# A change to a kernel

A Trainium2 kernel in raw Bass. Each change is traced through the code before it is run; then its result is given, and at the end why.

## The inputs

The reference program's inputs, by name, type and shape:

~~~text
x: float32 [16, 128, 256]
ctx_1024: float32 [16, 128, 256]
g_xattn: float32 [1]
g_ffn: float32 [1]
L0_xattn_ln_g: float32 [256]
L0_xattn_ln_b: float32 [256]
L0_xattn_cln_g: float32 [256]
L0_xattn_cln_b: float32 [256]
L0_xattn_Wq: float32 [256, 1024]
L0_xattn_Wkv: float32 [256, 128]
L0_xattn_Wo: float32 [1024, 256]
L0_xattn_Wff1: float32 [256, 2048]
L0_xattn_Wff2: float32 [1024, 256]
L0_ffn_gate_w: float32 [8, 256]
L0_ffn_up_w: float32 [8, 256, 256]
L0_ffn_up_b: float32 [8, 256]
L0_ffn_down_w: float32 [8, 256, 256]
L0_ffn_down_b: float32 [8, 256]
L0_ffn_sh_up_w: float32 [256, 256]
L0_ffn_sh_up_b: float32 [256]
L0_ffn_sh_down_w: float32 [256, 256]
L0_ffn_sh_down_b: float32 [256]
~~~

## The kernel

This version passes the check below. Parts that the changes do not touch are left out, as marked.

~~~python
from contextlib import ExitStack
import numpy as np
import concourse.bass as bass
from concourse import mybir
F32 = mybir.dt.float32
F32R = mybir.dt.float32r
I32 = mybir.dt.int32
ALU = mybir.AluOpType
ACT = mybir.ActivationFunctionType
AX = mybir.AxisListType
P = 128
NB, D = 16, 256
H, DH = 16, 64
FF = 1024
NE, HID = 8, 256
KT = D // P
NG = NB // 2
GT = 2 * P
NU = 8
# ... lines 20 to 30 left out
MIX_LAST = [n for n in MIX_MID if n not in ["TXc", "TXx"] + NEXT] + ["RK"]
def mix_index(name, g, first, last):
    if g is None:
# ... lines 34 to 40 left out
def mix_bank(name, g, first, last):
    if g is None or first:
        return mix_index(name, g, first, last) % 3
    return (len(MIX_PRO) + len(MIX_FIRST) + (MIX_LAST if last else MIX_MID).index(name)) % 3
CHUNKS_A = ["wkv", "wq0", "wq1", "ff1_0", "ff2_0", "wo_0", "ff1_1", "ff1_2", "ff2_1", "wo_1", "ff1_3"]
# ... lines 46 to 49 left out
NCA = len(CHUNKS_A)
NPOS = NE + 1
STEPS = 4
ST = 4 * P
TPS = ST // P
TILES = 2 * NB + NE - 1
WINDOW = 4
NWIN = (TILES + 1) // WINDOW
SHIFT = 3
assert (TILES - 3) % WINDOW == 0
NTOK = NB * P
REGION = NTOK + P
PAD_ROW = NE * REGION
NPAD = NE - 1
# ... lines 64 to 70 stand in the diff
NUSE = 10
RING = 8
def program(nc, x, ctx_in, g_xattn, g_ffn, ln_g, ln_b, cln_g, cln_b, Wq, Wkv, Wo, Wff1, Wff2,
            gate_w, up_w, up_b, down_w, down_b, sh_up_w, sh_up_b, sh_down_w, sh_down_b, out):
    stack = ExitStack()
    with stack:
        def sb(name, shape, dt=F32):
            return stack.enter_context(nc.sbuf_tensor(name, shape, dt))
        def sem(name):
            return stack.enter_context(nc.semaphore(name))
# ... lines 81 to 92 left out
        ones, before = gate_t[:, 4 * NE:4 * NE + P], gate_t[:, 4 * NE + P:4 * NE + 2 * P]
# ... lines 94 to 97 left out
        NROW = 4 + NE + 1 + NE
# ... lines 99 to 101 left out
        xs = sb("xs", [P, NB, D])
# ... lines 103 to 117 left out
        rows, dbrow = all_rows[0:NROW, :], all_rows[32:32 + NE + 1, :]
# ... lines 119 to 161 left out
        def pairs(rows, k):
            return rows[:, :, D:ROW].rearrange("p t (e k) -> p t e k", k=2)[:, :, :, k:k + 1].rearrange(
                "p t e k -> p t (e k)")
        tokens, tokens_last = [pairs(rows, 0).bitcast(I32) for rows in (xrow, xrow_last)]
# ... lines 166 to 170 left out
        window = consts[0:1, 272:272 + NWIN].bitcast(I32)
        tile_row = consts[0:1, 288:288 + 40].bitcast(I32)
        turn_f = consts[0:1, 336:336 + TILES + 2]
        turn = turn_f.bitcast(I32)
        iota_tile = consts[0:1, 384:384 + NTAB]
        upto = consts[0:1, 428:428 + NE * NE].rearrange("p (e f) -> p e f", e=NE)
        start_at = consts[0:1, 492:492 + NE].bitcast(I32)
# ... lines 178 to 185 stand in the diff
        upto_n = flat_ct[0:1, 0:NE * NE].rearrange("p (e f) -> p e f", e=NE)
# ... lines 187 to 193 stand in the diff
        hf = xn.rearrange("p a n -> p (a n)").rearrange("p (m n) -> p m n", m=KT)
        slot_rows = nc.dram_tensor("slot_rows", (IDLE_ROW + 4 * P, ROW), F32).ap()
# ... lines 196 to 209 left out
        chunk_split_done = [sem(f"chunk_split_done{n}") for n in range(NCA)]
        ring_hi_done = sem("ring_hi_done")
        ring_ready = sem("ring_ready")
# ... lines 213 to 269 left out
        shared_brow_in = sem("shared_brow_in")
        brow_in = sem("brow_in")
        tables_done = sem("tables_done")
# ... lines 273 to 284 left out
        up_filled = sem("up_filled")
        silu_done = sem("silu_done")
# ... lines 287 to 294 stand in the diff
                i = n % NSTAGE
                return (stage[:, i, :] if i < 2 else spare[:, 0:1024] if i == 2 else slow_stage), i
            i = (0, 1, 3, 0, 1, 3, 2, 0, 1)[n - NCA]
            return (stage[:, i, :] if i < 2 else pr.rearrange("p s h n -> p (s h n)") if i == 2
                    else slow_stage), i
        def tile_loop(eng, step):
            for t in range(-2, WINDOW + 2):
                step(t, t % 4, None)
            with eng.Fori(1, (TILES - 3) // WINDOW - 1) as i:
                for j in range(WINDOW):
                    step(i * WINDOW + (2 + j), (2 + j) % 4, (i, j))
            for t in range(TILES - 1 - WINDOW, TILES + 2):
                step(t, t % 4, None)
        def runs(t):
            return not isinstance(t, int) or 0 <= t < TILES
# ... lines 310 to 319 left out
        def expert_split(c):
            dst = shared if c == 0 else experts[:, (c - 1) * 2048:c * 2048].rearrange("p (m k n) -> p m k n", m=4, k=KT)
            return buffer(NCA + c)[0].rearrange("p (m k n) -> p m k n", m=2, k=KT), dst
        def chunk_loads(n):
            s, _ = buffer(n)
            if n >= NCA:
                c = n - NCA
# ... lines 327 to 344 left out
            eng.wait_ge(stage_full[buffer(n)[1]], stage_value(n))
        def split(eng, n):
# ... lines 347 to 352 stand in the diff
        def _(sp):
            def load_x(g):
                sp.dma_start(xs[:, 2 * g:2 * g + 2, :], x[2 * g:2 * g + 2].rearrange("b p d -> p b d")
                             ).then_inc(x_in[g], 16)
            def load_ctx(g):
                if g > 0:
                    sp.wait_ge(cnorm_done, g)
                sp.dma_start(ct[:, :, :], ctx_in[2 * g:2 * g + 2].rearrange("b p d -> p b d")
                             ).then_inc(ctx_loaded, 16)
            def load_chunk(n):
                buf = buffer(n)[1]
                before = [m for m in range(n) if buffer(m)[1] == buf]
                if before:
                    split(sp, before[-1])
                for dst, src in chunk_loads(n):
                    sp.dma_start(dst, src).then_inc(stage_full[buf], 16)
            load_ctx(0)
            load_x(0)
            for n in range(NCA):
# ... lines 372 to 377 left out
            sp.wait_ge(bias_split, 2)
            for a in range(2):
                for at, r in ((0, slice(5, 5 + NE)), (NE, slice(33, 33 + NE)), (2 * NE, slice(32, 33))):
                    sp.dma_start(bias_rows[a, at:at + r.stop - r.start],
                                 xmT[a][r, 0, (NB - 2) * P:NB * P].bitcast(F32)).then_inc(bias_stored, 16)
            load_ctx(2)
            for c in range(3):
                load_chunk(NCA + c)
            for g in range(3, NG):
                load_ctx(g)
            sp.wait_ge(bias_stored, 16 * 6)
            sp.wait_ge(mix_filled, mix_index("V", NG - 2, False, False) + 1)
            for a in range(2):
                sp.dma_start(shared_brow[a:a + 1, :].bitcast(F32), bias_rows[a, 2 * NE:2 * NE + 1]
                             ).then_inc(shared_brow_in, 16)
            sp.wait_ge(pad_done, 3)
            sp.wait_ge(starts_done, 1)
            for e in range(NE):
                first = sp.value_load(start_at[0:1, e:e + 1], min_val=0, max_val=PAD_ROW - AHEAD)
                sp.dma_start(slot_rows[bass.ds(first, AHEAD)].rearrange("(a p) n -> p a n", p=P),
                             pad_row.unsqueeze(1).broadcast_to((P, AHEAD // P, ROW))).then_inc(pads_stored, 16)
            pads = slot_rows[PAD_ROW:IDLE_ROW].rearrange("(a p) n -> p a n", p=P)
            sp.dma_start(pads[:, :, 0:D], pad_row[:, 0:D].unsqueeze(1).broadcast_to((P, NPAD, D))).then_inc(pads_stored, 16)
            for k in range(NPAD):
                sp.dma_start(pads[:, k, D:ROW], pad_pairs[k % 3].rearrange("p e k -> p (e k)")).then_inc(pads_stored, 16)
            for c in range(3, 6):
                load_chunk(NCA + c)
            sp.wait_ge(pT_filled, NG * NU)
            load_chunk(NCA + 6)
            load_chunk(NCA + 7)
            sp.wait_ge(wo_done, NG * NU)
            for a in range(2):
# ... lines 410 to 419 stand in the diff
                sp.dma_start(rows_g[:, slot_of, :], by_tile[bass.ds(unit, 1), :, 0:D].rearrange("a p n -> p (a n)")
                             ).then_inc(gathered[slot_of], 16)
                sp.dma_start(meta[:, bass.ds(t, 1), :].rearrange("p a n -> p (a n)"),
                             pairs_by_tile[bass.ds(unit, 1), :, bass.ds(packed & (NE - 1), 1), :].rearrange("a p e k -> p (a e k)")
# ... lines 424 to 436 stand in the diff
            with sp.Fori(1, (TILES - 3) // WINDOW) as i:
# ... lines 438 to 444 stand in the diff
            pool.wait_ge(ident_done, 1)
# ... lines 446 to 452 left out
            pool.iota(taken, [[REGION, NE]], base=0, channel_multiplier=0, allow_small_or_imprecise_dtypes=True)
# ... lines 454 to 461 left out
            def split_lo(n):
                src, hi, lo = chunk_split(n)
                pool.wait_ge(chunk_hi_done, n)
                pool.tensor_tensor(lo, src, hi.bitcast(F32), ALU.subtract).then_inc(chunk_split_done[n], 1)
            def transposed_lo(dst, count, ready):
                pool.wait_ge(tfh_done, count)
                pool.tensor_tensor(dst[1][:, :, :], tf[:, :, :], dst[0][:, :, :].bitcast(F32), ALU.subtract
                                   ).then_inc(ready, 1)
            def expert_lo(c):
                src, dst = expert_split(c)
                pool.wait_ge(ring_hi_done, c + 1)
                for m in range(2):
                    done = pool.tensor_tensor(dst[:, 2 * m + 1], src[:, m], dst[:, 2 * m].bitcast(F32), ALU.subtract)
                done.then_inc(ring_ready, 1)
            def send(rows, k):
                pool.indirect_dma_start(slot_rows[:, :], bass.IndirectOffsetOnAxis(ap=slot[:, k:k + 1], axis=0),
                                        rows[:, k // 2, :], None).then_inc(routed, 16)
            def iteration(g, first=False, last=False):
                for s in range(NU):
                    u = g * NU + s
                    pool.wait_ge(rden_done, u + 1)
                    pool.tensor_tensor(pr[:, s % 2], pr[:, s % 2],
                                       rden[:, s % 2, :].unsqueeze(2).broadcast_to((P, 4, P)),
                                       ALU.mult).then_inc(probs_ready, 1)
                    pool.wait_ge(uh_done, u + 1)
                    pool.tensor_tensor(uT[1][:, s % 2, :], uf[:, :], uT[0][:, s % 2, :].bitcast(F32),
                                       ALU.subtract).then_inc(u_ready, 1)
# ... lines 489 to 495 left out
                    if s == 5 and not first:
                        pool.wait_ge(routed, g * 64)
                        pool.tensor_tensor(tokens, tokens, token_step.unsqueeze(2).broadcast_to((P, 2, NE)), ALU.add
# ... lines 499 to 501 left out
                    if s == 2 and last:
# ... lines 503 to 513 left out
                        pool.iota(iota_tile, [[1, NTAB]], base=0, channel_multiplier=0, allow_small_or_imprecise_dtypes=True)
                        pool.iota(tokens_last, [[P, 2], [0, NE]], base=NTOK, channel_multiplier=1).then_inc(pad_done, 1)
# ... lines 516 to 525 stand in the diff
                if not last:
# ... lines 527 to 535 left out
            with pool.Fori(1, NG - 1) as g:
# ... lines 537 to 543 stand in the diff
            pool.wait_ge(token_done, NG + 1)
# ... lines 545 to 548 left out
                pool.dma_start(out[0, r, :], pad_row[r, 0:D]).then_inc(y_added[i], 16)
# ... lines 550 to 556 stand in the diff
                    due = pool.value_load(turn[0:1, t:t + 1], min_val=0, max_val=16)
# ... lines 558 to 568 left out
                pool.indirect_dma_start(out_rows, bass.IndirectOffsetOnAxis(ap=meta[:, t, 0:1].bitcast(I32), axis=0),
                                        ys[:, at:at + D], None, compute_op=ALU.add).then_inc(y_added[t % 4], 16)
# ... lines 571 to 573 left out
        def _(act):
            for i, v in enumerate((ln_g, ln_b, cln_g, cln_b, sh_up_b)):
                act.dma_start(rows[i:i + 1, :], v.rearrange("(a n) -> a n", a=1)).then_inc(rows_in, 16)
            act.dma_start(rows[5:5 + NE, :], up_b).then_inc(rows_in, 16)
            act.dma_start(rows[5 + NE:NROW, :], gate_w).then_inc(rows_in, 16)
            for i, v in enumerate((g_xattn, g_ffn)):
                act.dma_start(gates_in[:, i:i + 1], v.rearrange("(a n) -> a n", a=1).broadcast_to((P, 1))
# ... lines 581 to 584 left out
            def keys_hi(g, first, last):
                b = mix_ps[mix_bank("K", g, first, last)]
                act.wait_ge(mix_filled, mix_index("K", g, first, last) + 1)
                if g is not None:
# ... lines 589 to 614 left out
            def iteration(g, first=False, last=False):
                for s in range(NU + 2):
# ... lines 617 to 635 left out
                    if s == NU and not last:
                        transposed_hi("TXx", g, first, last, xnT[0])
# ... lines 638 to 649 left out
                    if s == 5 and not first:
# ... lines 651 to 658 stand in the diff
                        act.wait_ge(mix_filled, mix_index("X1T", g, first, last) + 1)
# ... lines 660 to 671 left out
            def second_exp(g):
                act.wait_ge(gap_done, g + 1)
                act.activation(second, gap, ACT.Exp).then_inc(gexp_done, 1)
            def expert_hi(c):
                src, dst = expert_split(c)
                landed(act, NCA + c)
                act.activation(dst[:, 0::2], src, ACT.Copy).then_inc(ring_hi_done, 1)
# ... lines 679 to 687 left out
            transposed_hi("TXx", None, False, False, xnT[0])
# ... lines 689 to 700 left out
            def hidden_hi(step):
                for m in range(KT):
                    act.wait_ge(up_filled, step * KT + m + 1)
                    if step > 0:
                        act.wait_ge(h_ready, step * KT + m - KT + 1)
                    act.activation(hf[:, m, :], up_ps[2 * (step % 2) + m][:, :], ACT.Silu, bias=cols[:, m, 4:5]
# ... lines 707 to 728 stand in the diff
            def tile_step(t, c, loop):
                if runs(t):
                    act.wait_ge(tile_up_filled, t + 1)
                    if not (isinstance(t, int) and t < 2):
# ... lines 733 to 737 left out
                if runs(t - 1):
                    act.wait_ge(hT_filled, t)
                    if not (isinstance(t, int) and t < 3):
# ... lines 741 to 745 left out
        def _(dve):
            def norm_step(call, k, lo, hi, g_ctx, g_x, g_x1, after):
# ... lines 748 to 753 left out
                if k < 3:
                    tiles = [None if g_ctx is None else [ct[:, i, :] for i in range(2)],
                             None if g_x is None else x_tiles(g_x), None if g_x1 is None else x_tiles(g_x1)][k]
# ... lines 757 to 821 left out
            def values_lo(g, first, last, gn):
                b = mix_ps[mix_bank("V", g, first, last)]
                dve.wait_ge(vh_done, gn + 1)
                dve.tensor_tensor(vv[1][:, :, DH:2 * DH], turned_values(b), vv[0][:, :, DH:2 * DH].bitcast(F32),
                                  ALU.subtract).then_inc(mix_freed, 1)
            def queries_lo(pair, g, first, last, gn):
                b = mix_ps[mix_bank(f"QP{pair}", g, first, last)]
                dve.wait_ge(qh_done, gn * 4 + (pair + 1))
                dve.tensor_tensor(q[1][:, 2 * pair:2 * pair + 2, :], halves(b, 2),
                                  q[0][:, 2 * pair:2 * pair + 2, :].bitcast(F32), ALU.subtract).then_inc(mix_freed, 1)
            def early_lo(n):
                src, hi, lo = chunk_split(n)
                dve.wait_ge(chunk_hi_done, n)
                dve.tensor_tensor(lo, src, hi.bitcast(F32), ALU.subtract).then_inc(chunk_split_done[n], 1)
# ... lines 836 to 855 left out
            for i, (name, dst, ready) in enumerate((("TXc", cnT, cnT_ready), ("TXx", xnT, xnT_ready))):
                transposed(name, None, False, False, 0)
                dve.wait_ge(tfh_done, i + 1)
                dve.tensor_tensor(dst[1], tf[:, :, :], dst[0].bitcast(F32), ALU.subtract).then_inc(ready, 1)
# ... lines 860 to 868 left out
            dve.tensor_tensor(gw_t[:, 1], gate_cols, gw_t[:, 0].bitcast(F32), ALU.subtract).then_inc(gw_done, 1)
# ... lines 870 to 882 left out
            def x1_lo(g, b):
                at = bass.ds(g * GT, GT)
                dve.wait_ge(xmh_done, g + 1)
                return dve.tensor_tensor(xmT[1][:, :, at], halves(b, KT), xmT[0][:, :, at].bitcast(F32), ALU.subtract)
            def iteration(g, first=False, last=False):
# ... lines 888 to 890 left out
                def small_steps(count):
                    nonlocal at_step
                    for at_step in range(at_step, at_step + count):
                        norm_step(call, at_step, lo, hi, None if last else g + 1, None if last else g + 1,
                                  None if first else g - 1, (xnorm_done, g + 1))
                    at_step += 1
                for s in range(NU + 2):
                    u = g * NU + s
                    if s < NU:
# ... lines 900 to 902 left out
                        dve.tensor_reduce(nmax[:, s % 2, :], halves(sc_ps[s % 2], 4), AX.X, ALU.max, negate=True
                                          ).then_inc(nmax_done, 1)
                    if s == 0 and not first:
# ... lines 906 to 909 left out
                        small_steps(2)
# ... lines 911 to 913 left out
                        norm_apply(call, x_tiles(g + 1), xn[:, 0:2, :], 2, xnorm_done)
# ... lines 915 to 930 stand in the diff
                        take_logits(g - 1, mix_ps[mix_bank("GL", g, first, last)]).then_inc(mix_freed, 1)
# ... lines 932 to 946 left out
                    if 1 <= s <= NU:
                        dve.wait_ge(pTh_done, u)
                        dve.tensor_tensor(pT[1][:, :], t_ps[:, :], pT[0][:, :].bitcast(F32), ALU.subtract
# ... lines 950 to 955 left out
                    if s < NU:
                        b = mix_ps[mix_bank(f"FF{s}", g, first, last)]
                        dve.wait_ge(tanh_done, u + 1)
                        dve.scalar_tensor_tensor(u1[:, :], th[:, :], 1.0, b[:, GT:2 * GT], ALU.add, ALU.mult
                                                 ).then_inc(u1_done, 1)
                        if s in (1, 2, 3):
                            small_steps(1)
# ... lines 963 to 967 left out
                        dve.scalar_tensor_tensor(uf[:, :], b[:, 0:GT], 0.5, u1[:, :], ALU.mult, ALU.mult
# ... lines 969 to 973 left out
                        choice_total(g - 1)
# ... lines 975 to 990 stand in the diff
                        transposed("TXx", g, first, last, g + 1)
# ... lines 992 to 1006 left out
                queries_lo(0, g, first, last, g + 1)
                if not first:
                    slot_sums(g - 1)
                queries_lo(1, g, first, last, g + 1)
# ... lines 1011 to 1019 left out
            def best_experts(n):
                dve.wait_ge(route_step, n * ROUTE_STEPS + 1)
                dve.tensor_tensor(gap, top[:, :, 1], top[:, :, 0], ALU.subtract).then_inc(gap_done, 1)
# ... lines 1023 to 1033 left out
            def choose(n):
                dve.wait_ge(route_step, n * ROUTE_STEPS + 4)
                dve.tensor_tensor(chosen[:, 0:2 * NE].rearrange("p (t e) -> p t e", t=2), hot[:, :, 0, :], hot[:, :, 1, :],
                                  ALU.add).then_inc(chosen_done, 1)
            def choice_total(n):
                dve.wait_ge(gexp_done, n + 1)
                dve.tensor_scalar(total, second, 1.0, 1e-20, ALU.add, ALU.add).then_inc(route_step, 1)
# ... lines 1041 to 1048 left out
            def weight_parts(n):
                dve.wait_ge(route_step, n * ROUTE_STEPS + 7)
                dve.tensor_tensor(weight8, weight.unsqueeze(3).broadcast_to((P, 2, 2, NE)), hot, ALU.mult
                                  ).then_inc(route_step, 1)
            def weight_sums(n, rows):
                dve.wait_ge(route_step, n * ROUTE_STEPS + 8)
                dve.tensor_tensor(pairs(rows, 1), weight8[:, :, 0, :], weight8[:, :, 1, :], ALU.add)
            def token_ranks(b):
                dve.tensor_tensor(rank, b[:, 0:2 * NE].rearrange("p (t e) -> p t e", t=2),
                                  taken.unsqueeze(1).broadcast_to((P, 2, NE)), ALU.add)
                return dve.tensor_copy(added, b[:, 2 * NE:3 * NE])
            def slot_parts(n):
                dve.tensor_tensor(taken, taken, added, ALU.add)
                dve.tensor_tensor(slots8, rank.unsqueeze(2).broadcast_to((P, 2, 2, NE)), hot, ALU.mult
                                  ).then_inc(route_step, 1)
            def slot_sums(n):
                dve.wait_ge(route_step, n * ROUTE_STEPS + 9)
                dve.tensor_reduce(slot_f, slots8, AX.X, ALU.add).then_inc(route_step, 1)
# ... lines 1067 to 1069 left out
            def residual(g):
                dve.wait_ge(wo_done, g * NU + NU)
                at = xs[:, bass.ds(g * 2, 2), :]
                dve.scalar_tensor_tensor(at, halves(out_ps, 2), gates[:, 0:1], at, ALU.mult, ALU.add
# ... lines 1074 to 1077 left out
            for g in range(2, NG):
                dve.wait_ge(x_in[g], 16)
# ... lines 1080 to 1087 stand in the diff
            def add_shared(j):
# ... lines 1089 to 1095 stand in the diff
            links = 0
            def link(ins):
                nonlocal links
                links += 1
                ins.then_inc(table_step, 1)
                dve.wait_ge(table_step, links)
            def tables():
                link(dve.tensor_scalar(count_i.bitcast(I32), taken[0:1, :], P - 1.0, None, ALU.add))
# ... lines 1104 to 1152 stand in the diff
            expert_numbers(g)
            hot_choices(g)
# ... lines 1155 to 1161 left out
            token_ranks(gl[:, GT + 2 * NE:]).then_inc(dn_freed, 1)
            dve.wait_ge(dn_freed, USE_GL + 1)
            slot_parts(g)
            slot_sums(g)
# ... lines 1166 to 1189 stand in the diff
                                      hsT[0][(c + 1) % 2][:, :, :].bitcast(F32), ALU.subtract).then_inc(hT_ready, 1)
                if runs(t - 2):
                    dve.wait_ge(tile_down_filled, t - 1)
                    b = (c + 2) % 4
                    if isinstance(t, int):
# ... lines 1195 to 1198 left out
                        elif n == RING // 2 - 1:
                            dve.wait_ge(ring_ready, NPOS)
                    else:
                        i, j = loop
                        weight = meta[:, bass.ds(i * WINDOW + j, 1), 1:2].rearrange("p a n -> p (a n)")
                        y_at = bass.ds(dve.snap((i & 1) * (WINDOW * D) + j * D), D)
                        dve.wait_ge(y_added[j], i * 16)
                    dve.tensor_scalar(ys[:, y_at], bank[6 + c % 2][:, 0:D], weight, None, ALU.mult).then_inc(y_copied, 1)
            tile_loop(dve, tile_step)
        @block.tensor
        def _(pe):
# ... lines 1210 to 1213 left out
            def mix(name, g, first, last):
                n = mix_index(name, g, first, last)
                if not (isinstance(n, int) and n < 3):
# ... lines 1217 to 1224 left out
            def norm_T(name, g, first, last, gn):
                b = mix(name, g, first, last)
                isx = name == "TXx"
                pe.wait_ge(xnorm_done if isx else cnorm_done, gn + 1)
                transposes(b, xn[:, 0:2] if isx else xn[:, 2:4]).then_inc(mix_filled, 1)
# ... lines 1230 to 1252 left out
            def logits(b, g):
                for k in range(KT):
                    done = matmul3(b[:, 0:GT], [w[k] for w in gw],
                                   [t[:, k, bass.ds(g * GT, GT)] for t in xmT], k == 0, k == KT - 1)
                return done
# ... lines 1258 to 1292 left out
            def iteration(g, first=False, last=False):
# ... lines 1294 to 1296 left out
                for s in range(NU + 2):
# ... lines 1298 to 1315 left out
                    if s == 6 and not last:
                        norm_T("TXc", g, first, last, g + 1)
# ... lines 1318 to 1334 left out
                    if s == 5 and not first:
                        gl = mix("GL", g, first, last)
                        pe.wait_ge(gw_done, 2)
                        pe.wait_ge(mix_freed, mix_index("X1T", g, first, last) + 1)
                        logits(gl, g - 1).then_inc(mix_filled, 1)
                    if s == 0:
# ... lines 1341 to 1348 stand in the diff
                        count_choices(mix("RK", g, first, last)[:, GT:], g - 1).then_inc(ranks_filled, 1)
                    if s == NU:
# ... lines 1351 to 1372 left out
                        done.then_inc(ff2_done, 1)
# ... lines 1374 to 1379 stand in the diff
                values(g, first, last, g + 1)
                queries(0, g, first, last, g + 1)
# ... lines 1382 to 1385 left out
            for k in range(KT):
                done = pe.transpose(bank[0][:, k * NROW:(k + 1) * NROW], rows[:, k * P:(k + 1) * P],
# ... lines 1388 to 1391 left out
            norm_T("TXc", None, False, False, 0)
            norm_T("TXx", None, False, False, 0)
            split(pe, 0)
            keys(None, False, False, 0)
            values(None, False, False, 0)
            split(pe, 1)
            split(pe, 2)
# ... lines 1399 to 1404 left out
            def down_bank(use):
                if use >= 4:
                    pe.wait_ge(dn_freed, use - 3)
                return dn_ps[use % 4]
            def add_bias(b, row):
                pe.matmul(b, pick, shared_brow if row is None else brow[:, bass.ds(row, D)], start=True, stop=False,
# ... lines 1411 to 1419 left out
            def shared_down(j, halves_of=(0, 1)):
                pe.wait_ge(h_ready, KT * j + KT)
                for pair in halves_of:
                    b = down_bank(USE_DOWN[j] + pair)
                    for i in range(2):
                        t = 2 * pair + i
                        add_bias(b[:, i * D:(i + 1) * D], None)
                        for k in range(KT):
                            done = matmul3(b[:, i * D:(i + 1) * D], [hh[:, j % 2, a, k, t * P:(t + 1) * P] for a in range(2)],
                                           [shared[:, 2 + a, k, 0:D] for a in range(2)], False, k == KT - 1)
                    done.then_inc(dn_filled, 1)
# ... lines 1431 to 1434 left out
            split(pe, NCA)
# ... lines 1436 to 1440 left out
            shared_up(2)
# ... lines 1442 to 1458 stand in the diff
            def tile_step(t, c, loop):
# ... lines 1460 to 1467 stand in the diff
                if loop is None and t == -2:
                    pe.wait_ge(silu_done, KT * (TPS - 1))
                if loop is None and t == 1:
                    pe.wait_ge(dn_freed, NUSE)
                if t == 0 if loop is None and t < WINDOW else k == 0:
                    w = loop[0] if loop else max(t - 2, 0) // WINDOW
                    experts_of = pe.value_load(window[0:1, bass.ds(w, 1)])
# ... lines 1475 to 1480 stand in the diff
                        done = matmul3(b, [x[:, c % 2, kt, :] for x in xg], [expert_w(e)(a, kt, 0, HID) for a in range(2)],
                                       False, kt == KT - 1)
                    done.then_inc(tile_up_filled, 1)
                if runs(t + 2):
                    g = (c + 2) % 4
                    pe.wait_ge(gathered[g], loop[0] * 32 + 64 if loop else 32 * ((t + 2) // 4 + 1))
# ... lines 1487 to 1496 left out
                if runs(t - 2):
                    e = pe.snap((experts_of >> (SHIFT * k)) & (NE - 1))
                    b = bank[6 + c % 2][:, 0:D]
                    pe.wait_ge(hT_ready, t - 1)
                    if not (isinstance(t, int) and t < 4):
# ... lines 1502 to 1525 left out
~~~

## The check

Each version is built for the chip and then run in the instruction-level simulator with its race detector on. The run must end, and the outputs must be finite and agree with the reference within bounds. A version can fail by a data race, a semaphore race, a deadlock, NaN or inf, wrong values, a read of memory that it has not written, or a refusal by the build. The simulator fills memory that was never written with NaN and refuses most reads of bytes that still belong to an earlier tile.

## Change 1, to the kernel above

~~~diff
--- before.py
+++ after.py
@@ -64,7 +64,7 @@
 IDLE_ROW = PAD_ROW + NPAD * P
 ROW = D + 2 * NE
 AHEAD = 2 * GT + P
-NTAB = 44
+NTAB = 40
 ROUTE_STEPS = 10
 USE_X1T, USE_GL = 0, 1
 USE_DOWN = [2, 4, 6, 8]
@@ -178,8 +178,9 @@
         meta = th[:, 0:2 * TILES].rearrange("p (t n) -> p t n", n=2)
         flat_ct = ct.rearrange("p a n -> p (a n)")
         tile_cmp = flat_ct[0:1, 0:NTAB * NE].rearrange("p (t e) -> p t e", e=NE)
-        tile_e, tile_start, tile_unit = [flat_ct[0:1, 352 + NTAB * i:352 + NTAB * (i + 1)] for i in range(3)]
-        tile_new = tile_start
+        tile_e, tile_sum, tile_m = [flat_ct[0:1, 352 + NTAB * i:352 + NTAB * (i + 1)] for i in range(3)]
+        tile_new = tile_sum
+        past = flat_ct[0:1, 472:480]
         ntiles, ends = flat_ct[0:1, 484:492], flat_ct[0:1, 492:500]
         pack = flat_ct[0:1, 500:500 + NWIN]
         count_i, count_t = slots8[0:1, 0, 0, :], slots8[0:1, 0, 1, :]
@@ -187,7 +188,6 @@
         xg = kz
         hs = ct
         hsT = [wkv, odd_h]
-        tile_m = flat_ct[0:1, 0:NTAB]
         pad_pairs = [flat_ct[:, 2 * NE * i:2 * NE * (i + 1)].rearrange("p (e k) -> p e k", k=2) for i in range(3)]
         ys = norm_probs.rearrange("p a n -> p (a n)")
         hh = q_t.rearrange("p a m n -> p (a m n)").rearrange("p (s a m n) -> p s a m n", s=2, a=2, m=KT)
@@ -287,8 +287,10 @@
         hh_done = sem("hh_done")
         h_ready = sem("h_ready")
         dn_filled = sem("dn_filled")
+        gl_filled = sem("gl_filled")
         dn_freed = sem("dn_freed")
         written = sem("written")
+        stored = sem("stored")
         block = stack.enter_context(nc.Block())
         def buffer(n):
             if n < NCA:
@@ -347,6 +349,8 @@
             eng.wait_ge(chunk_split_done[n] if n < NCA else ring_ready, 1 if n < NCA else n - NCA + 1)
         def turned_values(b):
             return b[:, 0:2 * P].rearrange("p (i n) -> p i n", i=2)[:, :, DH:P]
+        def tiles_of(rows, j):
+            return rows[2 + TPS * j:2 + TPS * j + TPS].rearrange("b p d -> p b d")
         def halves(bank_ap, two):
             return bank_ap[:, :].rearrange("p (a n) -> p a n", a=two)
         @block.sync
@@ -410,10 +414,6 @@
                 sp.dma_start(brow[a:a + 1, :].bitcast(F32),
                              bias_rows[a, 0:2 * NE].rearrange("(o r) d -> o (r d)", o=1)).then_inc(brow_in, 16)
             load_chunk(NCA + 8)
-            def store_tiles(j):
-                sp.wait_ge(dn_freed, USE_DOWN[j] + 2)
-                sp.dma_start(out[2 + TPS * j:2 + TPS * j + TPS].rearrange("b p d -> p b d"), xs[:, TPS * j:TPS * j + TPS, :]
-                             ).then_inc(written, 16)
             def load_tile(t, slot_of):
                 packed = sp.value_load(tile_row[0:1, bass.ds(t, 1)], min_val=0, max_val=(IDLE_ROW // P) * 16 - 1)
                 unit = sp.snap(packed >> 4)
@@ -424,13 +424,12 @@
                              ).then_inc(gathered[slot_of], 16)
             by_tile = slot_rows.rearrange("(a p) n -> a p n", p=P)
             pairs_by_tile = by_tile[:, :, D:ROW].rearrange("a p (e k) -> a p e k", k=2)
-            store_tiles(0)
+            sp.wait_ge(dn_freed, USE_DOWN[0] + 2)
+            sp.dma_start(tiles_of(out, 0), xs[:, 0:TPS, :]).then_inc(written, 16)
             sp.wait_ge(tables_done, 1)
             sp.wait_ge(routed, 64 * (NG + 1))
             for t in range(4):
                 load_tile(t, t)
-            for j in range(1, TPS):
-                store_tiles(j)
             for t in range(4, 7):
                 sp.wait_ge(gT_filled, t - 3)
                 load_tile(t, t % 4)
@@ -438,7 +437,7 @@
                 for j in range(WINDOW):
                     sp.wait_ge(gT_filled, i * WINDOW + j)
                     load_tile(i * WINDOW + (3 + j), (3 + j) % 4)
-            sp.wait_ge(written, 16 * TPS)
+            sp.wait_ge(written, 16)
         @block.gpsimd
         def _(pool):
             pool.memset(ident[:, :], 0.0).then_inc(ident_done, 1)
@@ -516,10 +515,8 @@
                         pool.wait_ge(pad_done, 2)
                         pool.affine_select(out=upto, in_=upto, compare_op=ALU.is_ge, fill=0.0,
                                            base=0, pattern=[[1, NE], [-1, NE]], channel_multiplier=0).then_inc(pad_done, 1)
-                    if s == 6 and last:
-                        expert_lo(0)
-                    if s == 7 and last:
-                        expert_lo(1)
+                    if s in (5, 6) and last:
+                        expert_lo(s - 5)
                     if first:
                         for n in CHUNK_SLOT.get(s, []):
                             split_lo(n)
@@ -537,7 +534,6 @@
                 iteration(g)
             iteration(NG - 1, last=True)
             expert_lo(2)
-            expert_lo(3)
             pool.wait_ge(pads_stored, 16 * (NE + 1 + NPAD))
             pool.wait_ge(slots_done, NG)
             pool.wait_ge(row_copied, NG)
@@ -550,7 +546,17 @@
             pool.wait_ge(slots_done, NG + 1)
             for k in range(4):
                 send(xrow_last, k)
-            pool.wait_ge(written, 16 * TPS)
+            def store_tiles(j):
+                pool.wait_ge(dn_freed, USE_DOWN[j] + 2)
+                pool.dma_start(tiles_of(out, j), xs[:, TPS * j:TPS * j + TPS, :]).then_inc(stored, 16)
+            expert_lo(5)
+            store_tiles(1)
+            expert_lo(6)
+            store_tiles(2)
+            expert_lo(7)
+            store_tiles(3)
+            pool.wait_ge(written, 16)
+            pool.wait_ge(stored, 16 * (TPS - 1))
             for t in range(TILES):
                 pool.wait_ge(y_copied, t + 1)
                 if t >= 1:
@@ -651,8 +657,8 @@
                         act.wait_ge(x1norm_done, g)
                         act.wait_ge(routed, g * 64)
                         act.activation(xrow[:, :, 0:D], xn[:, 0:2, :], ACT.Copy).then_inc(row_copied, 1)
-                    if s in (5, 6) and last:
-                        expert_hi(s - 5)
+                    if s in (4, 5) and last:
+                        expert_hi(s - 4)
                     if s == 6 and not first:
                         second_exp(g - 1)
                     if s == 4 and not first:
@@ -707,22 +713,22 @@
                                    ).then_inc(silu_done, 1)
                     act.wait_ge(silu_done, step * KT + m + 1)
                     if m == 0 and step >= 2:
-                        act.wait_ge(dn_filled, USE_DOWN[step - 2] + 2)
+                        act.wait_ge(dn_filled, USE_DOWN[step - 2] + 1)
                     act.activation(hh[:, step % 2, 0, m, :], hf[:, m, :], ACT.Copy).then_inc(hh_done, 1)
             expert_hi(2)
             hidden_hi(0)
+            hidden_hi(1)
             expert_hi(3)
             act.wait_ge(dn_filled, USE_X1T + 1)
             act.wait_ge(bias_stored, 16 * 6)
             x1_hi(NG - 1, dn_ps[USE_X1T % 4])
+            hidden_hi(2)
             expert_hi(4)
-            hidden_hi(1)
+            second_exp(NG - 1)
+            hidden_hi(3)
             expert_hi(5)
-            second_exp(NG - 1)
-            hidden_hi(2)
             act.wait_ge(ff2_done, NG * NU)
             expert_hi(6)
-            hidden_hi(3)
             expert_hi(7)
             act.wait_ge(wo_done, NG * NU)
             expert_hi(8)
@@ -915,16 +921,16 @@
                     if s == 7 and not first:
                         choice_inverse(g - 1)
                     if s == 1:
-                        small_steps(4)
-                    elif s in (2, 3):
-                        small_steps(1)
+                        queries_lo(2, g, first, last, g)
+                    if s in (1, 2, 3):
+                        small_steps((2, 2, 1)[s - 1])
                     if s == 1 and last:
                         dve.wait_ge(xnT_ready, NG)
                         dve.tensor_copy(start_at, taken[0:1, :]).then_inc(starts_done, 1)
                     if s >= 2:
                         attended_lo(u - 2)
                     if s in (2, 3):
-                        small_steps(5 - s)
+                        small_steps(s)
                     if s == 5 and not last:
                         norm_apply(call, [ct[:, i, :] for i in range(2)], xn[:, 2:4, :], 0, cnorm_done)
                     if s == 6 and not first:
@@ -975,16 +981,14 @@
                     if s == 7 and not first:
                         dve.wait_ge(routed, g * 64)
                         weight_sums(g - 1, xrow)
-                    if s == 0:
-                        queries_lo(2, g, first, last, g)
                     if s == 2:
                         queries_lo(3, g, first, last, g)
                     if s == 0 and first:
                         dve.wait_ge(ctx_loaded, 32)
                         dve.wait_ge(x_in[1], 16)
                         small_steps(2)
-                    if s == 0:
-                        small_steps(1)
+                    if s == 3:
+                        small_steps(2)
                     if s == 3 and not first:
                         norm_apply(call, x_tiles(g - 1), xn[:, 0:2, :], 4, x1norm_done)
                     if s == NU - 1 and not last:
@@ -1080,8 +1084,8 @@
             with dve.Fori(1, NG - 1) as g:
                 iteration(g)
             iteration(NG - 1, last=True)
-            def hidden_lo(step):
-                for m in range(KT):
+            def hidden_lo(step, ms=(0, 1)):
+                for m in ms:
                     dve.wait_ge(hh_done, step * KT + m + 1)
                     dve.tensor_tensor(hh[:, step % 2, 1, m, :], hf[:, m, :], hh[:, step % 2, 0, m, :].bitcast(F32),
                                       ALU.subtract).then_inc(h_ready, 1)
@@ -1089,7 +1093,7 @@
                 for pair in range(2):
                     use = USE_DOWN[j] + pair
                     at = xs[:, TPS * j + 2 * pair:TPS * j + 2 * pair + 2, :]
-                    dve.wait_ge(dn_filled, use + 1)
+                    dve.wait_ge(dn_filled, use)
                     dve.wait_ge(dn_freed, use)
                     dve.scalar_tensor_tensor(at, halves(dn_ps[use % 4], 2), gates[:, 1:2], at, ALU.mult, ALU.add
                                              ).then_inc(dn_freed, 1)
@@ -1104,49 +1108,54 @@
                 link(dve.tensor_scalar(count_t.bitcast(I32), count_i.bitcast(I32), 7, None, ALU.logical_shift_right))
                 link(dve.scalar_tensor_tensor(ntiles, iota_e[0:1, :], -float(REGION // P), count_t.bitcast(I32),
                                               ALU.mult, ALU.add))
+                dve.tensor_scalar(past, ntiles, -16.0, 16.0 * (REGION // P) + 1.0, ALU.mult, ALU.add)
                 link(dve.tensor_tensor(upto_n, upto, ntiles.unsqueeze(1).broadcast_to((1, NE, NE)), ALU.mult))
                 link(dve.tensor_reduce(ends, upto_n, AX.X, ALU.add))
-                ends_t = ends.unsqueeze(1).broadcast_to((1, NTAB, NE))
-                link(dve.tensor_tensor(tile_cmp, iota_tile.unsqueeze(2).broadcast_to((1, NTAB, NE)), ends_t, ALU.is_ge))
+                link(dve.tensor_tensor(tile_cmp, iota_tile.unsqueeze(2).broadcast_to((1, NTAB, NE)),
+                                       ends.unsqueeze(1).broadcast_to((1, NTAB, NE)), ALU.is_ge))
                 link(dve.tensor_reduce(tile_e, tile_cmp, AX.X, ALU.add))
-                link(dve.tensor_tensor(tile_cmp, tile_cmp, ends_t, ALU.mult))
-                link(dve.scalar_tensor_tensor(tile_unit, tile_e, float(REGION // P), iota_tile, ALU.mult, ALU.add))
-                link(dve.tensor_reduce(tile_start, tile_cmp, AX.X, ALU.max))
-                dve.tensor_scalar(tile_m, tile_e, NE - 1.0, None, ALU.min)
-                link(dve.tensor_tensor(tile_unit, tile_unit, tile_start, ALU.subtract))
-                dve.scalar_tensor_tensor(tile_row[:, 0:40], tile_unit[:, 0:40], 16.0, tile_m[:, 0:40], ALU.mult, ALU.add
-                                         ).then_inc(tables_done, 1)
+                link(dve.tensor_tensor(tile_cmp, tile_cmp, past.unsqueeze(1).broadcast_to((1, NTAB, NE)), ALU.mult))
+                link(dve.tensor_reduce(tile_sum, tile_cmp, AX.X, ALU.add))
+                dve.scalar_tensor_tensor(tile_row, iota_tile, 16.0, tile_sum, ALU.mult, ALU.add).then_inc(tables_done, 1)
+            def window_table():
+                link(dve.tensor_scalar(tile_m, tile_e, NE - 1.0, None, ALU.min))
+                by_window = tile_m.rearrange("p (w k) -> p w k", k=WINDOW)
+                link(dve.tensor_copy(pack, by_window[:, 0:NWIN, 0]))
+                for k in range(1, WINDOW):
+                    link(dve.scalar_tensor_tensor(pack, by_window[:, 0:NWIN, k], float(1 << (SHIFT * k)), pack,
+                                                  ALU.mult, ALU.add))
+                for k in range(WINDOW, WINDOW + 2):
+                    link(dve.scalar_tensor_tensor(pack[:, 0:NWIN - 1], by_window[:, 1:NWIN, k - WINDOW],
+                                                  float(1 << (SHIFT * k)), pack[:, 0:NWIN - 1], ALU.mult, ALU.add))
+                dve.tensor_copy(window, pack).then_inc(tables_done, 1)
             def turn_table():
                 n = TILES - 1
                 link(dve.tensor_tensor(tile_new[:, 0:n], tile_e[:, 1:TILES], tile_e[:, 0:n], ALU.not_equal))
                 link(dve.scalar_tensor_tensor(tile_new[:, 0:n], tile_e[:, 1:TILES], float(NE), tile_new[:, 0:n],
                                               ALU.is_lt, ALU.mult))
                 dve.tensor_scalar(turn[:, 1:TILES], tile_new[:, 0:n], 16.0, None, ALU.mult)
-                by_window = tile_m.rearrange("p (w k) -> p w k", k=WINDOW)
-                link(dve.tensor_copy(pack, by_window[:, 0:NWIN, 0]))
-                for k in range(1, WINDOW + 2):
-                    link(dve.scalar_tensor_tensor(pack, by_window[:, k // WINDOW:k // WINDOW + NWIN, k % WINDOW],
-                                                  float(1 << (SHIFT * k)), pack, ALU.mult, ALU.add))
-                dve.tensor_copy(window, pack).then_inc(tables_done, 1)
             def expert_lo(c):
                 src, dst = expert_split(c)
                 dve.wait_ge(ring_hi_done, c + 1)
                 dve.wait_ge(ring_ready, c)
                 dve.tensor_tensor(dst[:, 1::2], src, dst[:, 0::2].bitcast(F32), ALU.subtract).then_inc(ring_ready, 1)
             g = NG - 1
+            hidden_lo(0, (0,))
             residual(g)
             dve.wait_ge(x1_done, NG)
             for k in range(LN_STEPS):
+                if k == 3:
+                    hidden_lo(0, (1,))
                 norm_step(NG + 1, k, 4, 6, None, None, g, (x1norm_done, g))
             norm_apply(NG + 1, x_tiles(g), xrow_last[:, :, 0:D], 4, x1norm_done)
-            hidden_lo(0)
+            hidden_lo(1)
             dve.wait_ge(dn_filled, USE_X1T + 1)
             x1_lo(g, dn_ps[USE_X1T % 4]).then_inc(dn_freed, 1)
-            expert_lo(4)
+            expert_lo(3)
             gl = dn_ps[USE_GL % 4]
-            dve.wait_ge(dn_filled, USE_GL + 1)
+            dve.wait_ge(gl_filled, 1)
             dve.tensor_copy(lgT_last, gl[0:NE, 0:GT]).then_inc(lgt_done, 1)
-            hidden_lo(1)
+            hidden_lo(2)
             link(take_logits(g, gl))
             best_logits(g)
             best_experts(g)
@@ -1166,24 +1175,23 @@
             dve.wait_ge(routed, 64 * NG)
             slot_numbers(g)
             add_shared(0)
-            expert_lo(5)
-            hidden_lo(2)
+            hidden_lo(3)
+            expert_lo(4)
+            add_shared(1)
             dve.wait_ge(pad_done, 3)
             dve.wait_ge(pads_stored, 16 * (NE + 1 + NPAD))
             tables()
-            add_shared(1)
+            window_table()
             turn_table()
-            expert_lo(6)
-            hidden_lo(3)
-            expert_lo(7)
-            add_shared(2)
-            expert_lo(8)
-            add_shared(3)
             def tile_step(t, c, loop):
                 if runs(t + 2):
                     dve.wait_ge(xgh_done, t + 3)
                     dve.tensor_tensor(xg[1][:, c % 2], halves(bank[c % 2], 4)[:, 0:2, :], xg[0][:, c % 2].bitcast(F32),
                                       ALU.subtract).then_inc(xg_ready, 1)
+                if isinstance(t, int) and t < 0:
+                    add_shared(t + 4)
+                if isinstance(t, int) and t == -1:
+                    expert_lo(8)
                 if runs(t - 1):
                     dve.wait_ge(hTh_done, t)
                     dve.tensor_tensor(hsT[1][(c + 1) % 2][:, :, :], halves(bank[4 + (c + 1) % 2], 4)[:, 0:2, :],
@@ -1341,8 +1349,6 @@
                         queries(2, g, first, last, g)
                     if s == 2:
                         queries(3, g, first, last, g)
-                    if s == NU - 1 and not last:
-                        norm_T("TXx", g, first, last, g + 1)
                     if s == NU and not last:
                         keys(g, first, last, g + 1)
                     if s == NU and last:
@@ -1374,6 +1380,8 @@
                     if 2 <= s <= NU:
                         chunk([5, 9][(s - 2) // 4])
                         project(u - 2, s - 2, False)
+                    if s == NU - 1 and not last:
+                        norm_T("TXx", g, first, last, g + 1)
                 attend(g * NU + (NU - 1), NU - 1, False)
                 if last:
                     return
@@ -1442,17 +1450,18 @@
             pe.wait_ge(mix_freed, len(MIX_PRO) + len(MIX_FIRST) + (NG - 2) * len(MIX_MID) + len(MIX_LAST))
             pe.wait_ge(x1norm_done, NG)
             transposes(down_bank(USE_X1T), xrow_last).then_inc(dn_filled, 1)
+            pe.wait_ge(shared_brow_in, 32)
+            shared_down(0, (0,))
             gl = down_bank(USE_GL)
             pe.wait_ge(dn_freed, USE_X1T + 1)
-            logits(gl, NG - 1).then_inc(dn_filled, 1)
-            pe.wait_ge(shared_brow_in, 32)
-            shared_down(0, (0,))
+            logits(gl, NG - 1).then_inc(gl_filled, 1)
+            shared_down(0, (1,))
             pe.wait_ge(lgt_done, NG)
             turn_logits(gl, lgT_last)
-            shared_down(0, (1,))
+            shared_down(1, (0,))
             count_choices(gl[:, GT + 2 * NE:], NG - 1).then_inc(ranks_filled, 1)
-            shared_down(1)
             shared_up(3)
+            shared_down(1, (1,))
             shared_down(2)
             shared_down(3)
             experts_of = None
@@ -1460,8 +1469,6 @@
                 nonlocal experts_of
                 k = loop[1] if loop else t - 2 if t < 2 else (t - 2) % WINDOW
                 if loop is None and t == 0:
-                    for n in range(NE):
-                        split(pe, NCA + 1 + n)
                     pe.wait_ge(brow_in, 32)
                     pe.wait_ge(tables_done, 2)
                     pe.wait_ge(silu_done, KT * TPS)
@@ -1475,6 +1482,10 @@
                 if runs(t):
                     e = pe.snap((experts_of >> (SHIFT * (k + 2))) & (NE - 1))
                     b = bank[2 + c % 2][:, 0:HID]
+                    if loop is None and t < 4:
+                        pe.wait_ge(ring_ready, e + 2)
+                    elif loop is None and t == 4:
+                        split(pe, NCA + NE)
                     pe.wait_ge(xg_ready, t + 1)
                     add_bias(b, e * D)
                     for kt in range(KT):
~~~

### Trace

1. The hunks, in order.
- `NTAB` goes 44 to 40.
- The `flat_ct` names become `tile_e, tile_sum, tile_m`, plus `past` at 472:480. The old `tile_m` goes.
- Semaphores `gl_filled` and `stored` and helper `tiles_of` are new.
- SP keeps only store 0 on `written`; Pool stores 1 to 3 on `stored`.
- Pool runs `expert_lo` 0, 1 at s = 5, 6, then 2, and after its last sends 5, 6, 7. ACT moves `expert_hi` 0, 1 to s = 4, 5.
- The ACT tail is reordered, and the `hh` wait becomes `USE_DOWN[step - 2] + 1`.
- DVE moves `queries_lo(2)` and the small steps.
- `hidden_lo` takes `ms`, and `add_shared` waits `dn_filled` at `use`.
- The tables are rewritten.
- DVE keeps `expert_lo` 3, 4, 8; `add_shared(2)`, `add_shared(3)` and `expert_lo(8)` enter `tile_step`.
- PE moves `norm_T("TXx")`, reorders the shared products, and replaces nine splits by `pe.wait_ge(ring_ready, e + 2)`.

2. Table space. `tile_cmp` takes 0:320, `tile_e` 352:392, `tile_sum` 392:432, `tile_m` 432:472, `past` 472:480, `ntiles` 484:492, `ends` 492:500 and `pack` 500:510 (NWIN = 40 // 4 = 10). Nothing overlaps among these. `iota_tile` ends at 424, before `upto` at 428. `by_window` has exactly 10 rows, and for k = 4, 5 it reads rows 1:10 into `pack[:, 0:9]`, so it stays in bounds.

3. Table values. REGION // P is 17. Each expert passed adds 16·17 + 1 − 16·ntiles, so the row is 16·(t + 17e − tiles passed) + e, as before. For idle tiles e is 8 rather than 7: does that break the packing? `packed >> 4` is unaffected, and `packed & 7` becomes 0, so pair 0 of a pad tile is read instead of pair 7. The store writes all of `pads[:, k, D:ROW]`, so pair 0 is written. Its contents come partly from lines left out; the one comparable iota shown, `tokens_last`, has step 0 over experts. No fault follows from the printed lines.

4. Does `turn` lose its signal? `turn_table` now follows the second `tables_done`, but Pool loads `turn` after `y_copied`, which DVE raises later in its own queue, after many waited instructions. That closes the read.

5. Small steps. Old, non-first iteration: 2 + 1 at s = 0, 4 at s = 1, 1 + 3 at s = 2, 1 + 2 at s = 3, and one in each FF block at s = 1, 2, 3: 17. New: 2, then 2 + 2 + 1, then 2 + 3, then 2, then 3: 17. All are done before the s = 3 `norm_apply`, so the counts agree. The moved `queries_lo(2)` and `norm_T("TXx")` depend on bank lists in lines left out; the verdict does not rest on them.

6. `dn_filled` now counts X1T as 1, shared_down(0) as 2, 3 and shared_down(1) as 4, 5, because logits raise `gl_filled`. `add_shared` for use u waits for u, which is right. `hidden_hi(2)` waits 3 and `hidden_hi(3)` waits 5, each after both pairs of the step whose `hh` slot it overwrites. Is there a cycle? `hidden_hi(3)` needs shared_down(1) pair 1, which needs `dn_freed` 2 from `token_ranks`, which needs `second_exp`, and ACT issues that before `hidden_hi(3)`. No cycle appears.

7. `out` stores: Pool waits `written` 16 and `stored` 48 before the accumulating DMAs. Store 3 waits `dn_freed` 10 from DVE's t = −1 step, while the gathers that step needs depend on sends issued before the stores. This closes.

8. `ring_ready` now has interleaved producers. Pool's code is `pool.wait_ge(ring_hi_done, c + 1)`, two subtractions, then `done.then_inc(ring_ready, 1)`. DVE's code additionally has `dve.wait_ge(ring_ready, c)`. Pool makes 0, 1, 2; DVE 3, 4; Pool 5, 6, 7; DVE 8. The handover 2 to 3 is closed by DVE's wait for 3, and 7 to 8 by its wait for 8. The handover 4 to 5 goes from DVE to Pool, where `expert_lo` has no wait on `ring_ready`.

9. Does something else put Pool's 5 behind DVE's 4? Pool first waits `slots_done` NG + 1, then sends. DVE's order is `slot_numbers(g)`, `add_shared(0)`, `hidden_lo(3)`, `expert_lo(4)`. The slot numbers are published before expert 4 is split, so this wait orders only expert 3 before Pool's expert 5.

10. Does `ring_hi_done` 6 help? ACT runs `hidden_hi(3)` and then `expert_hi(5)`. `hidden_hi(3)` needs `h_ready` up to 6, from `hidden_lo(2)`, and `dn_filled` 5. Neither needs `expert_lo(4)`. Chunk 5 uses buffer 3, whose previous user is chunk 2, so its load waits `ring_ready` 3. After `hidden_hi(3)`, DVE's `hidden_lo(3)` then `expert_lo(4)` and ACT's `expert_hi(5)` then Pool's `expert_lo(5)` proceed side by side. The `dn_freed` wait for 6 in `store_tiles(1)`, which would order Pool after DVE's `add_shared(1)`, comes after `expert_lo(5)`. The Trainium skill's architecture page states that engines have their own instruction streams and synchronise only through semaphores, so queue position gives no order here.

11. Who can be misled? With experts 0 to 3 done the count is 4, and the fifth increment may be DVE's for 4 or Pool's for 5. SP's `load_chunk(NCA + 8)` uses buffer 1, whose previous user is chunk 4, so `split(sp, ...)` waits `ring_ready` 5. If Pool arrives first, chunk 8 is loaded over `stage[:, 1]` while DVE may still read chunk 4 from it. PE's `ring_ready` at `e + 2` is also exposed: for e = 3 it waits 5 for chunk 4. PE passes `tables_done` 2 first, which DVE raises after `expert_lo(4)`, so that use is covered; SP has no such cover before its load, since its own `tables_done` wait comes after `load_chunk(NCA + 8)`.

12. Experts 6 and 7 on Pool come after `store_tiles(1)`, hence after expert 4. The ambiguity is confined to increments five and six, which is enough, because SP waits exactly at five.

13. Ranking. The table, count and bank changes close where their lines are printed. The remaining fault is the unordered pair of `ring_ready` increments from DVE and Pool, with SP's wait for 5 able to be met by either. The overwrite of the stage buffer is its consequence and depends on timing; the ambiguous wait exists on every schedule. The forecast is a semaphore race.

Verdict before the run: it fails with a semaphore race (chance of passing: 12 in 100).

### Result

The version failed with a semaphore race.

~~~text
SemaphoreRace: SP (I-259) waits for semaphore $130 ring_ready >= 5, which can be met by DVE (I-3513) (incremented it to 5) and also by Pool (I-912) (incremented it to 6): on hardware the wait may pass after either.
~~~

## Trying a fix

Steps 8 to 11 found this: SP's wait for `ring_ready` >= 5 admits DVE's increment to 5 (expert 4) or Pool's to 6 (expert 5). A repair can order Pool's increment after DVE's; a wait ahead of Pool's `expert_lo(5)` does so. The other handovers already have one.

~~~diff
--- before.py
+++ after.py
@@ -550,4 +550,5 @@
                 pool.wait_ge(dn_freed, USE_DOWN[j] + 2)
                 pool.dma_start(tiles_of(out, j), xs[:, TPS * j:TPS * j + TPS, :]).then_inc(stored, 16)
+            pool.wait_ge(ring_ready, 5)
             expert_lo(5)
             store_tiles(1)
~~~

Pool's increment to 6 now follows the five that SP counts, so it can no longer stand in for DVE's. The risk is a deadlock, but DVE reaches expert 4 without Pool's experts 5 to 7, and Pool's last sends are issued before the wait. No count or space changes. What remains is a second fault in the moved bank uses or the left-out lines that the first one hid. Chance of passing: 77 in 100.

The patched version passed the check.

The run confirms that with the wait the check ends without a race or a deadlock; the patched version was not run on a chip. The patch cures the fault: Pool cannot begin expert 5's low parts before DVE has finished expert 4's. It gives up the overlap of those two. `store_tiles(1)` came after both already: it follows `expert_lo(5)` in Pool's queue and waits for `dn_freed` 6 from DVE's `add_shared(1)`, which follows expert 4. `pool.wait_ge(ring_ready, c)` in Pool's `expert_lo` is another place. The change's hunks passed together, none tested alone.

## Why change 1 failed

The rule, which the message states in part: an increment that a wait for at least a count did not count is safe if it is ordered after the wait, or after the increments that the wait counted. Pool's increment for expert 5 was ordered after neither. Before the change Pool made increments 1 to 4 of `ring_ready` and DVE 5 to 9, so there was one handover, and `dve.wait_ge(ring_ready, c)` closed it. The change added a handover back to Pool, whose `expert_lo` had no such wait.

On a chip (not run) the Trainium skill's architecture page applies: engines run in parallel and synchronise only through semaphores. If Pool came first, SP could load chunk 8 over `stage[:, 1, :]` while DVE still reads chunk 4.

The trace in hindsight. The forecast was right, by the real cause. Steps 8 to 11 decided it, and they hold, as does step 12. Step 1 is false in "replaces nine splits": the removed loop runs over `range(NE)`, which is eight, and one split stays as `split(pe, NCA + NE)` at t = 4. Step 1 is also false in "DVE keeps `expert_lo` 3, 4, 8": expert 3 was Pool's before and moves to DVE. Neither slip bears on the forecast. The patched version supports steps 2 to 7 as far as its check reaches: tables, `dn_filled` counts and `out` stores passed unchanged. Step 5's bank lists and step 3's pad contents rested on left-out lines.

To carry over. When increments of one counting semaphore are dealt out to two engines, check every handover in both directions. For each wait for at least a count, check that every increment that it does not count is ordered after the wait, or after the increments that it counts, or that the waiter has already passed another wait that covers the count. Waiting for the other engine's last increment before adding one's own is one way to get this.
